# A change to a kernel

A Trainium2 kernel in raw Bass. Each change is traced through the code before it is run; then its result is given, and at the end why.

## The inputs

From the reference program:

~~~python
kernel_name = 'mk_recurrent_d4_jaxref_r8_c3e849'
~~~

The reference program's inputs, by name, type and shape:

~~~text
L0_attn_hidden_states: float32 [16, 256, 128]
L0_attn_alpha: float32 [1, 1, 128]
L0_attn_fc_w: float32 [128, 128]
L0_attn_fc_b: float32 [128]
L0_attn_fc_r_w: float32 [128, 128]
L0_attn_fc_r_b: float32 [128]
L0_attn_fc_i_w: float32 [128, 128]
L0_attn_fc_i_b: float32 [128]
L0_attn_fc_gate_w: float32 [128, 128]
L0_attn_fc_gate_b: float32 [128]
L0_attn_norm_w: float32 [128]
L0_attn_norm2_w: float32 [128]
L0_attn_mlp_gate_w: float32 [384, 128]
L0_attn_mlp_gate_b: float32 [384]
L0_attn_mlp_fc_w: float32 [384, 128]
L0_attn_mlp_fc_b: float32 [384]
L0_attn_out_w: float32 [128, 384]
L0_attn_out_b: float32 [128]
L0_ffn_wqkv: float32 [2, 128, 1536]
L0_ffn_q_scale: float32 [2, 64]
L0_ffn_k_scale: float32 [2, 64]
L0_ffn_wo: float32 [2, 512, 128]
L0_ffn_ln_g: float32 [2, 128]
L0_ffn_ln_b: float32 [2, 128]
L0_ffn_w1: float32 [2, 128, 682]
L0_ffn_b1: float32 [2, 682]
L0_ffn_w2: float32 [2, 341, 128]
L0_ffn_b2: float32 [2, 128]
L1_attn_w_attn: float32 [384, 128]
L1_attn_w_proj: float32 [128, 128]
L1_ffn_Wg: float32 [128, 8]
L1_ffn_bg: float32 [8]
L1_ffn_W1: float32 [8, 128, 512]
L1_ffn_b1: float32 [8, 512]
L1_ffn_W2: float32 [8, 512, 128]
L1_ffn_b2: float32 [8, 128]
L2_attn_Wqa: float32 [128, 64]
L2_attn_Wqb: float32 [64, 128]
L2_attn_Wkva: float32 [128, 32]
L2_attn_Wkvb: float32 [32, 64]
L2_attn_Wout: float32 [128, 128]
L2_attn_bout: float32 [128]
L2_ffn_W1: float32 [512, 128]
L2_ffn_b1: float32 [512]
L2_ffn_W2: float32 [128, 512]
L2_ffn_b2: float32 [128]
L3_attn_W_kv: float32 [128, 32]
L3_attn_g_kv: float32 [32]
L3_attn_W_kdec: float32 [32, 128]
L3_attn_W_vdec: float32 [32, 128]
L3_attn_W_q: float32 [128, 64]
L3_attn_W_qdec: float32 [64, 128]
L3_attn_W_krope: float32 [128, 512]
L3_attn_W_qrope: float32 [64, 512]
L3_attn_W_o: float32 [128, 128]
L3_ffn_w_freq_real: float32 [128, 128]
L3_ffn_w_freq_imag: float32 [128, 128]
L3_ffn_bias: float32 [128]
~~~

## The kernel

This version passes the check below. Parts that the changes do not touch are left out, as marked.

~~~python
from contextlib import ExitStack
import numpy as np
import concourse.bass as bass
from concourse import mybir
ALU = mybir.AluOpType
ACT = mybir.ActivationFunctionType
AX = mybir.AxisListType
F32 = mybir.dt.float32
BF16 = mybir.dt.bfloat16
I32, U32 = mybir.dt.int32, mybir.dt.uint32
P = 128
B, L = 16, 256
N = B * L
TILE = 512
NT = N // TILE
U = 4
H16, D8 = 16, 8
HP = H16 // 2
KEY_LAG, VALUE_ROW, RING = 4, 2, 4
# ... lines 20 to 23 left out
NEXP, EH = 8, 512
# ... lines 25 to 52 left out
    fr = (t[:, None] * inv[None, :]).astype(np.float32).astype(np.float64).T
    base = (half.astype(np.float64) + 0.4 * D64) / (1.4 * D64)
# ... lines 55 to 57 left out
        both = -0.5 * np.concatenate([sign * a, a], 0).T
# ... lines 59 to 63 left out
    fr = np.outer(np.arange(L, dtype=np.float32), inv).astype(np.float32).astype(np.float64)
# ... lines 65 to 69 left out
    fr = np.outer(np.arange(L, dtype=np.float32), inv).astype(np.float32).astype(np.float64)
# ... lines 71 to 89 left out
    rows = np.stack([hi, mid, lo]).reshape(3, -1)
# ... lines 91 to 93 left out
    at, where = 0, {}
# ... lines 95 to 125 left out
        at, width = where[name]
# ... lines 127 to 142 left out
def layer_norm(k, call, src, dst, shift=False, affine=None, gate=None, jobs=()):
    nc, s = k.nc, k.s
    base = call * NT
    cols = lambda t: slice(t * TILE, (t + 1) * TILE)
    places, bank, col = [], 6, 0
# ... lines 148 to 159 left out
        block = ctx.enter_context(nc.Block())
        if shift or gate is not None:
            @block.gpsimd
            def _(pool):
                if shift:
                    rows = hs[64:128, :, :].rearrange("p u (b l) -> p (u b) l", l=L)
                    nc.gpsimd.memset(rows[:, :, 0:1], 0.0).then_inc(s.ln_zero, 1)
                    pool.wait_ge(s.ln_zero, k.shifts + 1)
                for t in range(NT):
                    if shift:
                        pool.wait_ge(s.ln_free, base + t + 1)
                        nc.gpsimd.tensor_copy(hs[0:64, t % U, :], src[0:64, cols(t)]).then_inc(s.ln_copied, 1)
                    else:
                        pool.wait_ge(s.gate_times, gate * NT + t + 1)
                        nc.gpsimd.tensor_tensor(src[:, cols(t)], src[:, cols(t)], k.Y[:, cols(t)], ALU.add
                                                ).then_inc(s.gate_added, 1)
# ... lines 176 to 198 left out
        def _(act):
            if gate is not None:
                for t in range(NT):
                    nc.scalar.activation(k.Y[:, cols(t)], k.Y[:, cols(t)], ACT.Silu).then_inc(s.silu, 1)
            def square(t):
                act.wait_ge(s.ln_centred, base + t + 1)
                nc.scalar.activation(sq[:, t % U, :], k.ps[:, t % U, :], ACT.Square).then_inc(s.ln_squared, 1)
            def rsqrt(t):
                act.wait_ge(s.ln_var, base + t + 1)
                nc.scalar.activation(rs[:, t % U, :], k.ps[:, U + t % U, :], ACT.Abs_reciprocal_sqrt, bias=k.eps5[:, 0:1]
                                     ).then_inc(s.ln_rstd, 1)
            def square_root(t):
                act.wait_ge(s.ln_rstd, base + t + 1)
                nc.scalar.activation(y2[:, t % U, :], rs[:, t % U, :], ACT.Square).then_inc(s.ln_rstd2, 1)
            norm_steps(act, (0, square), (2, rsqrt), (2, square_root))
# ... lines 214 to 250 left out
def rms_norm(k, call, src, dst, weight, rows=P, mean="mean", before=None):
    nc, s = k.nc, k.s
    base = call * NT
    cols = lambda t: slice(t * TILE, (t + 1) * TILE)
# ... lines 255 to 259 left out
        block = ctx.enter_context(nc.Block())
        x = lambda t: k.ps[0:rows, t % U, :] if before else src[:, cols(t)]
        @block.tensor
        def _(pe):
            def product(t):
                if before:
                    pe.wait_ge(s.rms_free, base + t + 1)
                    nc.tensor.matmul(k.ps[0:rows, t % U, :], before[0], before[1][:, cols(t)], start=True, stop=True
                                     ).then_inc(s.rms_product, 1)
            def square_mean(t):
                pe.wait_ge(s.rms_squared, base + t + 1)
                nc.tensor.matmul(k.ps[0:rows, U + t % U, :], k.cf(mean, rows=rows, n=rows), sq[0:rows, t % U, :],
                                 start=True, stop=True).then_inc(s.rms_mean, 1)
            norm_steps(pe, (0, product), (1, square_mean))
        @block.scalar
        def _(act):
            def square(t):
                act.wait_ge(s.rms_free, base + t + 1)
                if before:
                    act.wait_ge(s.rms_product, t + 1)
                nc.scalar.activation(sq[0:rows, t % U, :], x(t), ACT.Square).then_inc(s.rms_squared, 1)
            def rsqrt(t):
                act.wait_ge(s.rms_mean, base + t + 1)
                nc.scalar.activation(rs[0:rows, t % U, :], k.ps[0:rows, U + t % U, :], ACT.Abs_reciprocal_sqrt,
                                     bias=k.eps6[0:rows, 0:1]).then_inc(s.rms_rstd, 1)
            def square_root(t):
                act.wait_ge(s.rms_rstd, base + t + 1)
                nc.scalar.activation(y2[0:rows, t % U, :], rs[0:rows, t % U, :], ACT.Square).then_inc(s.rms_rstd2, 1)
            norm_steps(act, (0, square), (2, rsqrt), (2, square_root))
# ... lines 289 to 304 left out
def double_norm(k, call, rms_call, src, mid, dst, weight, rows=P, mean="mean", before=None, gate=None, jobs=(), load=None, ready=None):
    nc, s, ps = k.nc, k.s, k.ps
    base, rbase = call * NT, rms_call * NT
    cols = lambda t: slice(t * TILE, (t + 1) * TILE)
    places, bank, col = [], 6, 0
# ... lines 310 to 322 left out
        sb = lambda n, shape: ctx.enter_context(nc.sbuf_tensor(f"dn_{n}{call}", shape, F32))
# ... lines 324 to 326 left out
        block = ctx.enter_context(nc.Block())
        if load is not None:
            @block.sync
            def _(sp):
                sp.dma_start(load[0][:], load[1]).then_inc(s.load_late, 16)
        if gate is not None:
            @block.gpsimd
            def _(pool):
                for t in range(NT):
                    pool.wait_ge(s.gate_times, gate * NT + t + 1)
                    nc.gpsimd.tensor_tensor(src[:, cols(t)], src[:, cols(t)], k.Y[:, cols(t)], ALU.add).then_inc(s.gate_added, 1)
# ... lines 338 to 440 left out
def feed_forward(k, call, units, src, chunks, gate_w, gate_b, value_w, value_b, out_w, out_b, resid, dst):
    nc, s = k.nc, k.s
    nch = len(chunks)
    base = call * NT
    RH = 3 if value_w else 4
    with ExitStack() as ctx:
        gl = ctx.enter_context(nc.sbuf_tensor(f"ff_gl{call}", [P, RH, TILE], F32))
        hid = ctx.enter_context(nc.sbuf_tensor(f"ff_hid{call}", [P, RH, TILE], F32))
        block = ctx.enter_context(nc.Block())
# ... lines 450 to 480 left out
        def _(act):
            with act.Fori(0, NT // U) as turn:
                i = turn * U
                for n, (u, c) in enumerate(seq):
                    lo, w = chunks[c]
                    unit = units + i * nch + n
                    act.wait_ge(s.ff_gate, unit + 1)
                    if value_w:
                        act.wait_ge(s.ff_value_used, unit + 1)
                        to = gl[0:w, n % RH, :]
                    else:
                        act.wait_ge(s.ff_hid_used, unit + 1)
                        to = hid[0:w, n % RH, :]
                    g = nc.scalar.activation(to, k.ps[0:w, n % RH, :], ACT.Gelu, bias=gate_b(c, w))
                    g.then_inc(s.ff_gelu, 1)
# ... lines 496 to 523 left out
    XN, S, Y = k.XN, k.S, k.Y
# ... lines 525 to 527 left out
    sp = outer.enter_context(nc.sbuf_tensor("mix_sp", [P, 6], F32))
    with ExitStack() as ctx:
        ig = ctx.enter_context(nc.sbuf_tensor("mix_i", [P, 2, TILE], F32))
        block = ctx.enter_context(nc.Block())
        @block.tensor
        def _(pe):
            with pe.Fori(0, NT // 2) as turn:
                i = turn * 2
                for u in range(2):
                    pe.wait_ge(s.mix_used, i + u + 1)
                    for n, name in enumerate(("fr", "fi", "fc")):
                        nc.tensor.matmul(k.ps[:, 2 * n + u, :], w(name), Hb[:, tok(i + u)], start=True, stop=True
                                         ).then_inc(s.mix_product, 1)
        @block.scalar
        def _(act):
            nc.scalar.activation(sp[:, 0:1], w("alpha"), ACT.Abs).then_inc(s.sp_step, 1)
            act.wait_ge(s.sp_step, 1)
            nc.scalar.activation(sp[:, 1:2], sp[:, 0:1], ACT.Exp, scale=-1.0).then_inc(s.sp_step, 1)
            act.wait_ge(s.sp_step, 2)
            nc.scalar.activation(sp[:, 2:3], sp[:, 1:2], ACT.Ln, bias=k.cf("ones", n=1)).then_inc(s.sp_step, 1)
            with act.Fori(0, NT // 2) as turn:
                i = turn * 2
                for u in range(2):
                    act.wait_ge(s.mix_product, 3 * (i + u) + 2)
                    nc.scalar.activation(R[:, tok(i + u)], k.ps[:, u, :], ACT.Sigmoid, bias=w("fr_b"))
                    nc.scalar.activation(ig[:, u, :], k.ps[:, 2 + u, :], ACT.Sigmoid, bias=w("fi_b")
                                         ).then_inc(s.mix_sigmoid, 1)
        @block.vector
        def _(dve):
            nc.vector.tensor_scalar(sp[:, 3:4], w("alpha"), 0.0, None, ALU.max).then_inc(s.sp_max, 1)
            dve.wait_ge(s.sp_max, 1)
            dve.wait_ge(s.sp_step, 3)
            nc.vector.tensor_tensor(sp[:, 5:6], sp[:, 3:4], sp[:, 2:3], ALU.add).then_inc(s.sp_max, 1)
            dve.wait_ge(s.sp_max, 2)
            nc.vector.tensor_scalar(sp[:, 4:5], sp[:, 5:6], -8.0, None, ALU.mult).then_inc(s.sp_coef, 1)
            with dve.Fori(0, NT // 2) as turn:
                i = turn * 2
                for u in range(2):
                    dve.wait_ge(s.mix_sigmoid, i + u + 1)
                    dve.wait_ge(s.mix_product, 3 * (i + u) + 3)
                    nc.vector.scalar_tensor_tensor(out=Uv[:, tok(i + u)], in0=k.ps[:, 4 + u, :], scalar=w("fc_b"),
                                                   in1=ig[:, u, :], op0=ALU.add, op1=ALU.mult).then_inc(s.mix_used, 1)
# ... lines 570 to 572 left out
        block = ctx.enter_context(nc.Block())
        @block.tensor
        def _(pe):
            for t in range(NT):
                nc.tensor.matmul(k.ps[:, t, :], w("gate"), Hb[:, t * TILE:(t + 1) * TILE], start=True, stop=True
                                 ).then_inc(s.gate_product, 1)
        @block.scalar
        def _(act):
            act.wait_ge(s.sp_coef, 1)
            for c in range(NC):
                cols = slice(c * 2 * TILE, (c + 1) * 2 * TILE)
                nc.scalar.activation(R[:, cols], R[:, cols], ACT.Exp, scale=sp[:, 4:5]).then_inc(s.decay, 1)
            for c in range(NC):
                act.wait_ge(s.decay2, c + 1)
                nc.scalar.activation(a2[:, c, :], a2[:, c, :], ACT.Sqrt, scale=-1.0, bias=k.cf("ones", n=1)
                                     ).then_inc(s.keep, 1)
            for t in range(NT):
                act.wait_ge(s.gate_product, t + 1)
                nc.scalar.activation(GT[:, t * TILE:(t + 1) * TILE], k.ps[:, t, :], ACT.Gelu, bias=w("gate_b")
                                     ).then_inc(s.gate_ready, 1)
        @block.gpsimd
        def _(pool):
            for c in range(NC):
                cols = slice(c * 2 * TILE, (c + 1) * 2 * TILE)
                pool.wait_ge(s.decay, c + 1)
                nc.gpsimd.tensor_tensor(a2[:, c, :], R[:, cols], R[:, cols], ALU.mult).then_inc(s.decay2, 1)
            for t in range(NT):
                cols = slice(t * TILE, (t + 1) * TILE)
                pool.wait_ge(s.gated, t + 1)
                nc.gpsimd.tensor_tensor(Uv[:, cols], Uv[:, cols], XN[:, cols], ALU.add).then_inc(s.hs2, 1)
# ... lines 603 to 623 left out
def every_row(step, tail, slots):
    for i in range(B + tail):
        step(i, i % slots)
def done(i, lag):
    return min(max(i - lag + 1, 0), B) if isinstance(i, int) else i - lag + 1
def live(i, lag):
    return not isinstance(i, int) or 0 <= i - lag < B
LA_GROUPS = 2
def local_attention(k, layer, w, rope, X0, Yd):
    nc, s, ps = k.nc, k.s, k.ps
    row0 = layer * B
    QSLOTS, VSLOTS, MSLOTS = 4, 3, 2
# ... lines 636 to 638 left out
    with ExitStack() as ctx:
        sb = lambda n, shape, dt=F32: ctx.enter_context(nc.sbuf_tensor(f"la{layer}_{n}", shape, dt))
# ... lines 641 to 643 left out
        V = sb("v", [P, VSLOTS, NB, 4, D64])
# ... lines 645 to 667 left out
        block = ctx.enter_context(nc.Block())
# ... lines 669 to 797 left out
                    m = nc.tensor.matmul(ps[:, 1, 0:L], w("wo", c * P, P), oT[:, c, :], start=(c == 0), stop=(c == 3))
# ... lines 799 to 1005 left out
def quad_attention(k, call, scale, stack_rows, rounds, product_at, value_from, value_w, out_w, out_b, make):
    nc, s, ps = k.nc, k.s, k.ps
    slots = 4
    row0 = call * B
    rd0, sd0, md0 = k.rounds, k.stack_dmas, k.max_dmas
    with ExitStack() as ctx:
        sb = lambda n, shape, dt=F32: ctx.enter_context(nc.sbuf_tensor(f"at{call}_{n}", shape, dt))
        a = Core()
        a.row0, a.rd0, a.slots = row0, rd0, slots
# ... lines 1015 to 1017 left out
        SCORE, KEYED, VALUE, BACK = 3, 4, 5, 6
        KEY_LAG, VALUE_LAG = 5, 7
# ... lines 1020 to 1033 left out
        V = sb("v", [P, slots, 2, 8, 64])
# ... lines 1035 to 1046 left out
        block = ctx.enter_context(nc.Block())
# ... lines 1048 to 1101 left out
        def _(pe):
# ... lines 1103 to 1185 left out
            def keyed(i, n, x):
                row, p = KEYED + (x < KEY_LAG), (x - KEY_LAG) % HP
# ... lines 1188 to 1216 left out
            def step(i, n):
                for x in range(HP):
# ... lines 1219 to 1222 left out
                    if x % 2 == 1:
                        row = KEYED + (x < VALUE_LAG)
# ... lines 1225 to 1242 left out
        def _(act):
            a.act_init(act)
            def step(i, n):
                b = row0 + i
                for x in range(HP):
# ... lines 1248 to 1251 left out
                    row = KEYED + (x < KEY_LAG)
# ... lines 1253 to 1264 left out
                    if live(i, VALUE_ROW) and x == 2:
# ... lines 1266 to 1271 left out
                        to = V[:, (n - VALUE_ROW) % slots, :, :, :].rearrange("p q i (s c) -> p (q i s) c", c=32)
                        nc.scalar.copy(to[:, :, 0:D8], ps[:, 0, L:2 * L].rearrange("p (g d) -> p g d", d=D8)
                                       ).then_inc(s.at_vread, 1)
                    if live(i, BACK) and x == 3:
                        act.wait_ge(s.at_out, b - BACK + 1)
                        to = k.S[:, bass.ds((i - BACK) * L, L)]
# ... lines 1278 to 1281 left out
                        m.then_inc(s.at_stored, 1)
# ... lines 1283 to 1287 left out
        def _(dve):
            nc.vector.memset(a.Ks[:], 1.0).then_inc(s.at_zeroed, 1)
            def step(i, n):
                b = row0 + i
                for x in range(HP):
# ... lines 1293 to 1314 left out
                    if live(i, VALUE) and x == 7:
# ... lines 1316 to 1321 left out
                        nc.vector.tensor_tensor(ot[:].rearrange("p q (g s d) -> p (q g) s d", s=2, d=D8),
                                                each[:, :, 0:16].rearrange("p g (s d) -> p g s d", d=D8),
# ... lines 1324 to 1330 stand in the diff
    rd0, sd0, md0 = k.rounds, k.stack_dmas, k.max_dmas
    with ExitStack() as ctx:
        sb = lambda n, shape, dt=F32: ctx.enter_context(nc.sbuf_tensor(f"at{call}_{n}", shape, dt))
        a = Core()
        a.row0, a.rd0, a.slots = row0, rd0, slots
        make(a, sb)
        nm = 2
        last = stack_rows + 1
        xv = sb("xv", [value_from[0], slots, L])
        a.Qs = sb("qs", [P, slots, HP * L], a.dtype)
        a.Ks = sb("ks", [P, slots, HP * L], a.dtype)
        V = sb("v", [P, slots, 4, HP, 32])
# ... lines 1343 to 1355 left out
        KEYED = (((0, 0), (3, 256)), ((1, 0), (2, 192)))
        block = ctx.enter_context(nc.Block())
        @block.sync
        def _(sp):
# ... lines 1360 to 1362 left out
            def step(i, n):
# ... lines 1364 to 1370 left out
                if live(i, 1):
# ... lines 1372 to 1376 left out
                    for dst, src in a.stack_loads(nr):
                        sp.dma_start(dst, src).then_inc(s.at_stacked, 16)
                if live(i, 0):
                    a.wait_parts(sp, i)
                    if live(i, slots):
# ... lines 1382 to 1388 stand in the diff
            nc.gpsimd.memset(V[:], 0.0).then_inc(s.at_init, 1)
            pool.wait_ge(s.at_init, 4 * call + 2)
# ... lines 1391 to 1394 left out
            def step(i, n):
# ... lines 1396 to 1398 left out
                if live(i, VALUE_ROW - 1):
                    if live(i, VALUE_ROW - 1 + slots):
# ... lines 1401 to 1406 stand in the diff
            def earlier(i, x):
                if 6 <= i < B:
                    return
                at_least(pe, s.at_turned, row0 + done(i - (x <= 0), 5))
                at_least(pe, s.at_mt, row0 + done(i - (x <= 1), 3))
                at_least(pe, s.at_stored, row0 + done(i - (x <= 2), 5))
                at_least(pe, s.at_vread, row0 + done(i - (x <= 4), VALUE_ROW))
            def product(i, n, r):
                at_least(pe, s.at_used, rd0 + rounds * i + max(r - 1, 0))
# ... lines 1416 to 1424 left out
            def value_rows(i, n):
                earlier(i, 4)
                pe.wait_ge(s.at_fetched, row0 + done(i, VALUE_ROW))
# ... lines 1428 to 1448 left out
            def output(i):
# ... lines 1450 to 1452 left out
                nc.tensor.matmul(ps[:, 0, 0:L], out_w, oT[:], start=True, stop=True).then_inc(s.at_out, 1)
            def stacks(n, h, e, rows):
                r, c = slice(64 * e, 64 * e + rows), slice(h * L, (h + 1) * L)
                return a.Qs[r, n, c], a.Ks[r, n, c]
            def masks(bank, name, first, apart):
                for c in range(2):
                    for e in range(2):
                        r = slice(64 * e, 64 * e + 64)
                        out = ps[64 * c:64 * c + 64, bank + e, first:first + 2 * apart].rearrange("p (b t) -> p b t", b=2)[:, :, 0:64]
                        rows = k.cb(name, 64 * e, 64)[r, :].unsqueeze(1).to_broadcast([64, 2, 64])
                        m = nc.tensor.matmul(out, k.cb("ident", 64 * e, 64)[r, :], rows, start=False, stop=True,
                                             skip_group_check=True)
# ... lines 1465 to 1470 stand in the diff
                for j, col in SCORED[x % 2]:
                    for c in range(2):
                        for e in range(2):
                            q, kk = stacks(n, x // 2 * 2 + c, e, stack_rows)
# ... lines 1475 to 1492 left out
            def values(i, n, half, blocks):
# ... lines 1494 to 1497 left out
                for j in blocks:
                    unit = 0 if j in (0, 3) else 1
                    col = dict(KEYED[unit])[j]
                    for e in range(2):
                        for g in range(2):
                            to = 32 * (2 * e + g)
# ... lines 1504 to 1508 left out
            def step(i, n):
                for x in range(HP):
                    if live(i, 2):
                        scores(i - 2, (n - 2) % slots, x)
                    row = 3 + (x < KEY_LAG)
# ... lines 1514 to 1521 left out
                    if live(i, 0) and x in product_at:
                        product(i, n, product_at[x])
                    if live(i, VALUE_ROW) and x == 4:
                        value_rows(i, (n - VALUE_ROW) % slots)
                    if live(i, 4) and x == 7:
# ... lines 1527 to 1532 stand in the diff
            a.act_init(act)
            def step(i, n):
                b = row0 + i
                for x in range(HP):
# ... lines 1537 to 1540 left out
                    row = 3 + (x < KEY_LAG)
                    if live(i, row):
# ... lines 1543 to 1558 left out
                    if live(i, VALUE_ROW) and x == 4:
# ... lines 1560 to 1565 left out
                        to = V[:, (n - VALUE_ROW) % slots, :, :, :].rearrange("p j g c -> p (j g) c")
                        for c in range(2):
                            half = slice(64 * c, 64 * c + 64)
# ... lines 1569 to 1574 stand in the diff
            nc.vector.memset(a.Ks[:], 1.0).then_inc(s.at_zeroed, 1)
            def step(i, n):
                b = row0 + i
                for x in range(HP):
                    if live(i, 2):
# ... lines 1580 to 1585 left out
                        for j, col in SCORED[x % 2]:
                            m = nc.vector.tensor_reduce(m2[:, r, j, x // 2:HP:4], ps[:, 2:4, col:col + 64 * (j + 1)], AX.X,
                                                        ALU.max, negate=True)
                        m.then_inc(s.at_max, 1)
                    if live(i, 0):
                        a.vector_round(dve, i, n, x)
# ... lines 1592 to 1601 stand in the diff
                        at_least(dve, s.at_back, b - 4)
                        each = ps[:, 0, :].rearrange("p (g c) -> p g c", c=32)
                        nc.vector.reciprocal(rec[:], each[:, :, 16:18]).then_inc(s.at_rec, 1)
                        dve.wait_ge(s.at_rec, b - 3)
                        wide = [P, 16, 2, D8]
# ... lines 1607 to 1612 stand in the diff
def split_stacks(k, a, sb, name):
    nc, s = k.nc, k.s
# ... lines 1615 to 1617 left out
    scr = nc.dram_tensor(f"scratch_{name}", (a.slots, 9, P, L), BF16)
    def scratch_stores(i):
        to = scr[i % a.slots].rearrange("c p t -> p c t")
        part = a.parts[:, i % 2]
        again = lambda m, times: part[:, m:m + 1, L:2 * L].to_broadcast([P, times, L])
        return [(to[:, 0:3], part[:, :, 0:L]), (to[:, 3:6], again(0, 3)), (to[:, 6:8], again(1, 2)),
# ... lines 1624 to 1634 left out
    def leading(act, i, src):
        at_least(act, s.at_scratch, 64 * (a.row0 + i - 1))
        nc.scalar.copy(a.parts[:, i % 2, 0, :], src).then_inc(s.at_hi, 1)
# ... lines 1638 to 1648 left out
def alibi_attention(k, w, alibi, moe):
    nc, s, ps = k.nc, k.s, k.ps
    def make(a, sb):
# ... lines 1652 to 1663 left out
        def load(sp):
            for j, c, r in parts:
                sp.dma_start(k.Y[r, 0:half], alibi[j][:, c * half:(c + 1) * half]).then_inc(s.alibi_loaded, 16)
# ... lines 1667 to 1675 left out
        def cast(act):
            act.wait_ge(s.alibi_loaded, 64)
            nc.scalar.copy(rows16[:], k.Y[:, 0:half]).then_inc(s.alibi_cast, 1)
# ... lines 1679 to 1683 left out
        def act_round(act, i, n, x):
            if x == 4:
                act.wait_ge(s.at_product, a.rd0 + i + 1)
# ... lines 1687 to 1690 left out
        def vector_round(dve, i, n, x):
            if x == 4:
                a.rest(dve, i, ps[:, 0, :]).then_inc(s.at_res, 1)
                dve.wait_ge(s.at_res, a.row0 + i + 1)
                nc.vector.sem_inc(s.at_used, 1)
        a.vector_round = vector_round
    quad_attention(k, 0, float(1 / np.sqrt(8.0)), 54, 1, {4: (0,)}, (P, k.XN), w("wv"), w("wo"), None, make)
def rope8_attention(k, w, fold):
    nc, s, ps = k.nc, k.s, k.ps
    def make(a, sb):
# ... lines 1701 to 1708 left out
        def vector_round(dve, i, n, x):
            if x in (4, 5):
                r = x - 4
                dve.wait_ge(s.at_product, a.rd0 + 2 * i + r + 1)
                at_least(dve, s.at_sum, 2 * i + r - 1)
                nc.vector.tensor_tensor(ta[:, r, :], ps[:, 0, 0:L], w("cos"), ALU.mult)
                nc.vector.tensor_tensor(tb[:, r, :], ps[:, 0, L:2 * L], w("sin"), ALU.mult).then_inc(s.at_used, 1)
# ... lines 1716 to 1718 left out
        def pool_round(pool, i, n, x):
            if live(i, 0) and x in (5, 6):
                r = x - 5
                pool.wait_ge(s.at_used, a.rd0 + 2 * i + r + 1)
# ... lines 1723 to 1727 left out
        def act_round(act, i, n, x):
            if x == 6:
                act.wait_ge(s.at_sum, 2 * i + 2)
                a.leading(act, i, tq[:].rearrange("p a t -> p (a t)"))
            if x == 7:
# ... lines 1733 to 1739 stand in the diff
        a.dtype = F32
        a.scratched = lambda rows: 64 * a.row0 + 32 * rows
        ta, tb = sb("ta", [P, 2, 2 * L]), sb("tb", [P, 2, 2 * L])
        qk = sb("parts", [P, 2, 5, L])
        scr = nc.dram_tensor("scratch_latent", (a.slots, 2, 5 * P, L), F32)
# ... lines 1745 to 1752 left out
        def wait_parts(sp, i):
            sp.wait_ge(s.at_content, i + 1)
            sp.wait_ge(s.at_sum, 2 * B + 4 * (i + 1))
        a.wait_parts = wait_parts
        def product(i, r):
# ... lines 1758 to 1763 left out
            src = fold[:, P:5 * P] if r < 3 else w("kr")
# ... lines 1765 to 1767 left out
        def act_round(act, i, n, x):
            if x == 2:
                act.wait_ge(s.at_product, a.rd0 + 5 * i + 1)
# ... lines 1771 to 1773 left out
        def vector_round(dve, i, n, x):
            if x == 3:
                dve.wait_ge(s.at_content, i + 1)
                nc.vector.sem_inc(s.at_used, 1)
            p = PRODUCTS.get(x, 0)
            if p > 0:
                c, e = (p - 1) % 2, p % 2
                dve.wait_ge(s.at_product, a.rd0 + 5 * i + p + 1)
# ... lines 1782 to 1786 left out
                nc.vector.tensor_tensor(tb[:, e, L:2 * L], two[:, 0, :], sin[:, L:2 * L], ALU.mult).then_inc(s.at_used, 1)
        a.vector_round = vector_round
        def pool_round(pool, i, n, x):
            p = PRODUCTS.get(x, 0)
            if live(i, 0) and p > 0:
                c, e = (p - 1) % 2, p % 2
                pool.wait_ge(s.at_used, a.rd0 + 5 * i + p + 1)
                if p == 1:
                    at_least(pool, s.at_scratch, a.scratched(i))
# ... lines 1796 to 1802 stand in the diff
    XT = NCH + NEXP - 1
    XN, tokens = k.XN, k.Y
# ... lines 1805 to 1811 left out
    at = sb("at", [P, NCH, NEXP])
# ... lines 1813 to 1821 left out
    tiles = sb("tiles", [P, NEXP])
# ... lines 1823 to 1835 left out
    def sp_step(sp, i, weights):
        if i == 1:
            sp.dma_start(k.w2b[:], weights[1]).then_inc(s.load_moe, 16)
        if i == B - 1:
            sp.wait_ge(s.moe_scattered, 16 * NCH)
            sp.dma_start(k.Y[:], weights[0]).then_inc(s.load_moe, 16)
# ... lines 1842 to 1878 left out
            nc.tensor.matmul(ps[:, 2, n:2 * n], k.cf("before"), flat, start=True, stop=True
                             ).then_inc(s.moe_prefix, 1)
# ... lines 1881 to 1889 left out
    def dve_step(dve, i):
        n = NCH * NEXP
        wide = [P, NCH, NEXP]
        if i == FIRST:
# ... lines 1894 to 1898 left out
            nc.vector.tensor_reduce(best[:], gs[:], AX.X, ALU.max).then_inc(s.moe_hot, 1)
# ... lines 1900 to 1942 left out
def experts(k, g):
    nc, s, ps = k.nc, k.s, k.ps
# ... lines 1945 to 1952 left out
    with ExitStack() as ctx:
        sb = lambda n, shape, dt=F32: ctx.enter_context(nc.sbuf_tensor(f"moe_{n}", shape, dt))
# ... lines 1955 to 1964 left out
        with nc.Block() as block:
            @block.sync
            def _(sp):
                sp.wait_ge(s.moe_scattered, 16 * g.NCH)
                for j in range(2):
                    sp.dma_start(xs[:, cuts[j]:cuts[j + 1], :], g.by_tile(g.sorted_in, cuts[j], cuts[j + 1])
                                 ).then_inc(s.moe_sorted, 16)
                    sp.wait_ge(s.moe_sorted, 16 * (j + 1))
                for lo, hi in ((0, XT - 16), (XT - 16, XT - 4), (XT - 4, XT)):
                    sp.wait_ge(s.moe_stored, hi)
                    sp.dma_start(g.by_tile(sorted_out, lo, hi), ys[:, lo:hi, :]).then_inc(s.moe_kept, 16)
                sp.wait_ge(s.moe_kept, 48)
            @block.gpsimd
            def _(pool):
                pool.wait_ge(s.load_moe, 32)
                pool.wait_ge(s.moe_place, 2)
                for t in range(XT):
                    e = chosen(pool, t)
                    at_least(pool, s.moe_hidden, t - 2)
                    nc.gpsimd.tensor_copy(w1[:, t % 3, :], W1[:, bass.ds(e * EH, EH)]).then_inc(s.moe_fetched, 1)
            @block.tensor
            def _(pe):
# ... lines 1987 to 1989 left out
                def step(i):
                    if has(i, 1):
# ... lines 1992 to 1996 left out
                        for c in range(NHC):
                            mm = nc.tensor.matmul(ps[:, 2 + t % 2, c * P:(c + 1) * P], w1[:, t % 3, c * P:(c + 1) * P],
# ... lines 1999 to 2004 left out
                    if has(i, 3):
# ... lines 2006 to 2008 left out
                        for c in range(NHC):
                            mm = nc.tensor.matmul(ps[:, 6 + t % 2, 0:P], hT[:, t % 2, c * P:(c + 1) * P],
# ... lines 2011 to 2015 left out
            def _(act):
                def step(i):
                    if has(i, 0):
                        act.wait_ge(s.moe_turned, i + 1)
                        at_least(act, s.moe_hidden, i - 1)
                        nc.scalar.copy(xT[:, i % 2, :], ps[:, i % 2, 0:P]).then_inc(s.moe_features, 1)
                    if has(i, 1):
                        t = i - 1
                        act.wait_ge(s.moe_biased, t + 1)
                        at_least(act, s.moe_out, t - 1)
                        nc.scalar.activation(hT[:, t % 2, :], hr[:, t % 2, :], ACT.Relu).then_inc(s.moe_relu, 1)
                for i in range(XT + 1):
                    step(i)
            @block.vector
            def _(dve):
# ... lines 2031 to 2033 left out
                def step(i):
# ... lines 2035 to 2050 left out
def gathered_norm(k, call, g, dst, gate, load, jobs):
    nc, s, ps = k.nc, k.s, k.ps
    base = call * NT
    cols = lambda t: slice(t * TILE, (t + 1) * TILE)
    GR, HALF = 4, NT // 2
    places, bank, col = [], 6, 0
# ... lines 2057 to 2065 left out
    with ExitStack() as ctx:
        sb = lambda n, shape: ctx.enter_context(nc.sbuf_tensor(f"gn_{n}", shape, F32))
        rows = sb("rows", [P, g.NCH, P])
# ... lines 2069 to 2071 left out
        block = ctx.enter_context(nc.Block())
        @block.sync
        def _(sp):
            sp.dma_start(load[0][:], load[1]).then_inc(s.load_late, 16)
        @block.gpsimd
        def _(pool):
            for c in range(g.NCH):
                t = c // GR
                gathered = (s.moe_gathered0, s.moe_gathered1)[t % 2]
                if c % GR == 0:
                    at_least(pool, gathered, 16 * GR * (t // 2))
                nc.gpsimd.indirect_dma_start(rows[:, c, :], None, g.sorted_out,
                                             bass.IndirectOffsetOnAxis(k.place_i[:, c:c + 1], 0)).then_inc(gathered, 16)
        @block.tensor
        def _(pe):
# ... lines 2087 to 2097 left out
            def centre(t):
# ... lines 2099 to 2102 left out
                nc.tensor.matmul(middle(t), k.cf("centre"), k.X[:, cols(t)], start=True, stop=True).then_inc(s.ln_centred, 1)
# ... lines 2104 to 2123 left out
        def _(act):
            def swish(t):
                act.wait_ge(s.moe_back, NT + t + 1)
                nc.scalar.activation(k.Y[:, cols(t)], ps[:, 2 + t % 2, :], ACT.Silu).then_inc(s.silu, 1)
# ... lines 2128 to 2138 left out
            for half in range(2):
                tiles = range(half * HALF, (half + 1) * HALF)
# ... lines 2141 to 2149 left out
        def _(dve):
            def folded():
                dve.wait_ge(s.fold, k.folds)
                for (out, a, b), at in zip(jobs, places):
                    nc.vector.tensor_copy(out, at).then_inc(s.folded, 1)
            def gated(t):
                dve.wait_ge(s.silu, gate * NT + t + 1)
                nc.vector.tensor_tensor(k.Y[:, cols(t)], k.S[:, cols(t)], k.Y[:, cols(t)], ALU.mult).then_inc(s.gate_times, 1)
                dve.wait_ge(s.gate_times, gate * NT + t + 1)
                nc.vector.tensor_tensor(k.X[:, cols(t)], k.X[:, cols(t)], k.Y[:, cols(t)], ALU.add).then_inc(s.gate_added, 1)
# ... lines 2160 to 2170 left out
            for half in range(2):
                tiles = range(half * HALF, (half + 1) * HALF)
# ... lines 2173 to 2178 left out
def ternary(k, call, wt):
    nc, s, ps = k.nc, k.s, k.ps
    n = 512
    with ExitStack() as ctx:
# ... lines 2183 to 2186 left out
        block = ctx.enter_context(nc.Block())
# ... lines 2188 to 2204 left out
            nc.vector.sem_inc(s.tern, 1)
        @block.tensor
# ... lines 2207 to 2257 stand in the diff
        self.load_const = new("load_const")
        self.load_l0a = new("load_l0a")
# ... lines 2260 to 2346 left out
        self.at_used = new("at_used")
# ... lines 2348 to 2363 left out
        self.at_stored = new("at_stored")
# ... lines 2365 to 2400 left out
        self.fold = new("fold")
        self.folded = new("folded")
        self.lin_product = new("lin_product")
        self.silu = new("silu")
        self.gate_times = new("gate_times")
        self.gate_added = new("gate_added")
        self.out_stored = new("out_stored")
def program(nc, x, cast, conf, rope0, alibi_q, alibi_k, l0a, l0f0, l0f1, l1, moe, moeb, l2, l3, out):
    with ExitStack() as ctx:
# ... lines 2410 to 2412 left out
        sb = lambda n, shape, dt=F32: ctx.enter_context(nc.sbuf_tensor(n, shape, dt))
        k.X, k.XN, k.S, k.Y = (sb(n, [P, N]) for n in ("x", "xn", "s", "y"))
# ... lines 2415 to 2418 left out
        k.ps = ctx.enter_context(nc.psum_tensor("ps", [P, 8, TILE], F32))
# ... lines 2420 to 2422 left out
        with stack:
            new = lambda n, shape, dt=F32: stack.enter_context(nc.sbuf_tensor(n, shape, dt))
            f0, f1, r0 = new("w_l0f0", [P, W_L0F[1]]), new("w_l0f1", [P, W_L0F[1]]), new("w_l0t", [P, W_L0T[1]])
            with nc.sbuf_tensor("w_l0a", [P, W_L0A[1]], F32) as a0:
                with nc.Block() as block:
                    @block.sync
                    def _(sp):
                        sp.dma_start(conft[:], conf).then_inc(s.load_const, 16)
                        for t in range(4):
                            cols = slice(t * N // 4, (t + 1) * N // 4)
                            sp.dma_start(k.X[:, cols], x[:, cols]).then_inc(s.load_x, 16)
                        sp.dma_start(raw, cast).then_inc(s.load_const, 16)
                        sp.dma_start(a0[:], l0a).then_inc(s.load_l0a, 16)
                        sp.dma_start(r0[:], rope0).then_inc(s.load_l0f, 16)
                        sp.dma_start(f0[:], l0f0).then_inc(s.load_l0f, 16)
                        sp.dma_start(f1[:], l0f1).then_inc(s.load_l0f, 16)
                        sp.wait_ge(s.load_x, 64)
                    @block.vector
                    def _(dve):
                        nc.vector.memset(k.eps5[:], 1e-5).then_inc(s.credit, 1)
                        nc.vector.memset(k.eps6[:], 1e-6).then_inc(s.credit, 1)
                        nc.vector.sem_inc(s.ln_free, U)
                        nc.vector.sem_inc(s.rms_free, U)
                        nc.vector.sem_inc(s.ff_gelu, CREDIT)
                        nc.vector.sem_inc(s.ff_value_used, CREDIT)
                        nc.vector.sem_inc(s.ff_hid_used, CREDIT)
                        nc.vector.sem_inc(s.ff_out_used, 2)
                        nc.vector.sem_inc(s.mix_used, 2)
                        dve.wait_ge(s.load_const, 32)
                        nc.vector.tensor_copy(castt[:], raw).then_inc(s.credit, 1)
# ... lines 2453 to 2460 left out
                def _(sp):
                    sp.wait_ge(s.load_l0f, 48)
            hid = k.XN
            for layer, t in enumerate((f0, f1)):
                w = pack(t, W_L0F[0])
                src = k.XN if layer == 0 else k.Y
# ... lines 2467 to 2478 left out
                def _(sp):
                    sp.dma_start(t1[:], l1).then_inc(s.load_late, 16)
                    sp.wait_ge(s.load_late, 16)
# ... lines 2482 to 2484 left out
        with ExitStack() as inner:
            t2 = inner.enter_context(nc.sbuf_tensor("w_l2", [P, W_L2[1]], F32))
            fold = inner.enter_context(nc.sbuf_tensor("l2_fold", [P, 5, P], F32))
            w2 = pack(t2, W_L2[0])
            qa, kva = w2("qaT", rows=64), w2("kvaT", rows=32)
            gathered_norm(k, 4, k.moe, k.XN, 1, (t2, l2),
                          jobs=[(fold[:, 0, :], qa, w2("qb", rows=64)), (fold[:, 1, :], qa, w2("qbr", rows=64)),
                                (fold[:, 2, :], kva, w2("kb", rows=32)), (fold[:, 3, :], kva, w2("kbr", rows=32)),
                                (fold[:, 4, :], kva, w2("vb", rows=32))])
            rope8_attention(k, w2, fold)
            ternary(k, 0, w2("f1"))
            ternary(k, 1, w2("f2"))
            feed_forward(k, 3, NT * 9, k.XN, [(c * P, P) for c in range(4)], lambda lo, n: w2("f1", lo, n),
                         lambda c, n: w2("f1b", c, 1), None, None, lambda c, n: w2("f2", c * P, P), w2("f2b"), None, k.Y)
        with ExitStack() as inner:
            t3 = inner.enter_context(nc.sbuf_tensor("w_l3", [P, W_L3[1]], F32))
            fold = inner.enter_context(nc.sbuf_tensor("l3_fold", [P, 5 * P], F32))
            w3 = pack(t3, W_L3[0])
            qa = w3("qT", rows=64)
# ... lines 2504 to 2517 stand in the diff
        at, n = where[0][name]
        a = np.asarray(a)
        a = a.reshape(a.shape[0], -1)
        assert a.shape[1] == n, (name, a.shape, n)
        packed[:a.shape[0], at:at + n] = a
    return packed
def chunked(a, rows=P):
    return a.reshape(-1, rows, a.shape[1]).transpose(1, 0, 2).reshape(rows, -1)
# ... lines 2526 to 2528 left out
    out, at = [], 0
# ... lines 2530 to 2533 left out
def kernel(**inputs):
# ... lines 2535 to 2583 left out
    packs["l3"] = lay(W_L3, wkv=a["W_kv"], gkv=col(a["g_kv"]), kd=a["W_kdec"][:, DH], vd=a["W_vdec"][:, BLOCK_V], qT=a["W_q"].T,
                      qd=a["W_qdec"][:, DH], qr=a["W_qrope"][:, dh32], kr=a["W_krope"][:, dh32], wo=a["W_o"][BLOCK_O, :],
                      fr=f["w_freq_real"], fi=f["w_freq_imag"], fb=col(f["bias"]),
# ... lines 2587 to 2593 left out
~~~

## The check

Each version is built for the chip and then run in the instruction-level simulator with its race detector on. The run must end, and the outputs must be finite and agree with the reference within bounds. A version can fail by a data race, a semaphore race, a deadlock, NaN or inf, wrong values, a read of memory that it has not written, or a refusal by the build. The simulator fills memory that was never written with NaN and refuses most reads of bytes that still belong to an earlier tile.

## Change 1, to the kernel above

~~~diff
--- before.py
+++ after.py
@@ -1324,7 +1324,7 @@
                                                 rec[:].unsqueeze(3).to_broadcast(wide), ALU.mult).then_inc(s.at_divided, 1)
                 a.dve_side(dve, i)
             every_row(step, BACK, slots)
-def row_attention(k, call, scale, stack_rows, rounds, product_at, value_from, value_w, out_w, out_b, make):
+def row_attention(k, call, scale, stack_rows, rounds, product_at, value_from, value_w, out_w, make):
     nc, s, ps = k.nc, k.s, k.ps
     slots = 3
     row0 = call * B
@@ -1382,7 +1382,10 @@
                         at_least(sp, s.at_stacked, 16 * (sd0 + nst * (i - slots + 1)))
                     for dst, src in a.scratch_stores(n):
                         sp.dma_start(dst, src).then_inc(s.at_scratch, 16)
-            every_row(step, 5, slots)
+                if live(i, 6):
+                    a.store_row(sp, i - 6)
+            every_row(step, 6, slots)
+            sp.wait_ge(s.out_stored, 16 * B)
         @block.gpsimd
         def _(pool):
             nc.gpsimd.memset(m2[:], 0.0).then_inc(s.at_init, 1)
@@ -1401,6 +1404,8 @@
                         at_least(pool, s.at_vprod, row0 + r - slots + 1)
                     nc.gpsimd.tensor_copy(xv[:, nr, :], value_from[1][0:value_from[0], bass.ds(r * L, L)]
                                           ).then_inc(s.at_fetched, 1)
+                if live(i, 5):
+                    a.add_row(pool, i - 5)
             every_row(step, 5, slots)
         @block.tensor
         def _(pe):
@@ -1465,6 +1470,8 @@
                 return m
             def scores(i, n, x):
                 u = HP * (row0 + i) + x
+                if i == 0 and x == 0:
+                    a.linear_read(pe)
                 if x == 0:
                     pe.wait_ge(s.at_stacked, 16 * (sd0 + nst * (i + 1)))
                 at_least(pe, s.at_max, u)
@@ -1527,6 +1534,8 @@
                         turn(i)
                     if live(i, 4) and x in VALUES:
                         values(i - 4, (n - 4) % slots, *VALUES[x])
+                if i == 1:
+                    a.linear(pe)
             every_row(step, 5, slots)
         @block.scalar
         def _(act):
@@ -1569,6 +1578,8 @@
                             m = nc.scalar.copy(to[half, :, D8 * c:D8 * (c + 1)],
                                                ps[half, 0, 0:L].rearrange("p (g d) -> p g d", d=D8))
                         m.then_inc(s.at_vread, 1)
+                if i == 1:
+                    a.gates(act)
             every_row(step, 5, slots)
         @block.vector
         def _(dve):
@@ -1592,10 +1603,7 @@
                     if live(i, 5) and x == 2:
                         dve.wait_ge(s.at_out, b - 4)
                         to = k.S[:, bass.ds((i - 5) * L, L)]
-                        if out_b is None:
-                            m = nc.vector.tensor_copy(to, ps[:, 0, 0:L])
-                        else:
-                            m = nc.vector.tensor_scalar(to, ps[:, 0, 0:L], out_b, None, ALU.add)
+                        m = nc.vector.tensor_tensor(to, ps[:, 0, 0:L], to, ALU.mult)
                         m.then_inc(s.at_stored, 1)
                     if live(i, 4) and x == 7:
                         dve.wait_ge(s.at_turn, b - 3)
@@ -1607,6 +1615,8 @@
                         nc.vector.tensor_tensor(ot[:].rearrange("p q (g s d) -> p (q g) s d", s=2, d=D8),
                                                 each[:, :, 0:16].rearrange("p g (s d) -> p g s d", d=D8),
                                                 rec[:].unsqueeze(3).to_broadcast(wide), ALU.mult).then_inc(s.at_divided, 1)
+                if i == 1:
+                    a.fold_copies(dve)
             every_row(step, 5, slots)
 def nothing(*_):
     pass
@@ -1733,7 +1743,7 @@
                 a.middle(act, i)
         a.act_round = act_round
     quad_attention(k, 1, float(D8 ** -0.5), 48, 2, {4: (0,), 5: (1,)}, (P, k.XN), fold[:, 4, :], w("wo"), w("bo"), make)
-def latent_attention(k, w, fold, kvn):
+def latent_attention(k, w, fold, kvn, out):
     nc, s, ps = k.nc, k.s, k.ps
     PRODUCTS = {2: 0, 3: 1, 5: 2, 6: 3, 7: 4}
     def make(a, sb):
@@ -1796,7 +1806,53 @@
                 nc.gpsimd.tensor_tensor(qk[:, (p - 1) // 2, 1 + c:4 + c:2, :], ta[:, e, :].rearrange("p (a t) -> p a t", a=2),
                                         tb[:, e, :].rearrange("p (a t) -> p a t", a=2), ALU.add).then_inc(s.at_sum, 1)
         a.pool_round = pool_round
-    row_attention(k, 2, float(40.0 ** -0.5), 40, 5, PRODUCTS, (32, kvn), w("vd", rows=32), w("wo"), None, make)
+        AT, M = sb("at", [P, 2, P]), sb("m", [P, P])
+        folds = k.folds
+        k.folds += 3
+        tiles = [6, 7, 1, 4, 5, 6, 7, 1]
+        GATES = 3 * NT
+        def linear(pe):
+            for j, pairs in enumerate(((("fr", "dc"), ("fi", "ds")), (("fi", "dc"), ("fr", "dsn")))):
+                for e, (one, other) in enumerate(pairs):
+                    m = nc.tensor.matmul(ps[:, 2 + j, 0:P], w(one), w(other), start=(e == 0), stop=(e == 1))
+                m.then_inc(s.fold, 1)
+            pe.wait_ge(s.folded, folds + 2)
+            for e, other in enumerate(("dcm", "dsm")):
+                m = nc.tensor.matmul(ps[:, 7, 0:P], AT[:, e, :], w(other), start=(e == 0), stop=(e == 1))
+            m.then_inc(s.fold, 1)
+            pe.wait_ge(s.folded, folds + 3)
+            pe.wait_ge(s.at_used, a.rd0 + 5 * 2)
+            for t in range(NT):
+                if t >= 5:
+                    pe.wait_ge(s.silu, GATES + t - 4)
+                nc.tensor.matmul(ps[:, tiles[t], :], M[:], k.XN[:, t * TILE:(t + 1) * TILE], start=True, stop=True
+                                 ).then_inc(s.lin_product, 1)
+        def linear_read(pe):
+            pe.wait_ge(s.silu, GATES + NT)
+        a.linear, a.linear_read = linear, linear_read
+        def fold_copies(dve):
+            for j in range(2):
+                dve.wait_ge(s.fold, folds + j + 1)
+                nc.vector.tensor_copy(AT[:, j, :], ps[:, 2 + j, 0:P]).then_inc(s.folded, 1)
+            dve.wait_ge(s.fold, folds + 3)
+            nc.vector.tensor_copy(M[:], ps[:, 7, 0:P]).then_inc(s.folded, 1)
+        a.fold_copies = fold_copies
+        def gates(act):
+            for t in range(NT):
+                act.wait_ge(s.lin_product, t + 1)
+                nc.scalar.activation(k.S[:, t * TILE:(t + 1) * TILE], ps[:, tiles[t], :], ACT.Silu, bias=w("fb")
+                                     ).then_inc(s.silu, 1)
+        a.gates = gates
+        def add_row(pool, r):
+            row = slice(r * L, (r + 1) * L)
+            pool.wait_ge(s.at_stored, a.row0 + r + 1)
+            nc.gpsimd.tensor_tensor(k.X[:, row], k.X[:, row], k.S[:, row], ALU.add).then_inc(s.gate_added, 1)
+        a.add_row = add_row
+        def store_row(sp, r):
+            sp.wait_ge(s.gate_added, GATES + r + 1)
+            sp.dma_start(out[:, r * L:(r + 1) * L], k.X[:, r * L:(r + 1) * L]).then_inc(s.out_stored, 16)
+        a.store_row = store_row
+    row_attention(k, 2, float(40.0 ** -0.5), 40, 5, PRODUCTS, (32, kvn), w("vd", rows=32), w("wo"), make)
 def routing(k, w, sb):
     nc, s, ps = k.nc, k.s, k.ps
     NCH = N // P
@@ -2207,51 +2263,6 @@
         def _(pe):
             pe.wait_ge(s.tern, 8 * call + 1)
             nc.tensor.matmul(ps[:, 0, 0:1], k.cf("mean"), part[:, 0:1], start=True, stop=True).then_inc(s.tern_mean, 1)
-def fold_products(k, sem, jobs):
-    nc, ps = k.nc, k.ps
-    done = k.folds
-    k.folds += len(jobs)
-    with nc.Block() as block:
-        @block.tensor
-        def _(pe):
-            for j, (out, pairs) in enumerate(jobs):
-                m, n = out.shape[0], out.shape[-1]
-                for e, (a, b) in enumerate(pairs):
-                    mm = nc.tensor.matmul(ps[0:m, j, 0:n], a, b, start=(e == 0), stop=(e == len(pairs) - 1))
-                mm.then_inc(k.s.fold, 1)
-        @block.vector
-        def _(dve):
-            for j, (out, pairs) in enumerate(jobs):
-                m, n = out.shape[0], out.shape[-1]
-                dve.wait_ge(k.s.fold, done + j + 1)
-                nc.vector.tensor_copy(out, ps[0:m, j, 0:n]).then_inc(k.s.folded, 1)
-def gated_linear(k, call, weight, bias, src, out):
-    nc, s, ps = k.nc, k.s, k.ps
-    base = call * NT
-    cols = lambda t: slice(t * TILE, (t + 1) * TILE)
-    with nc.Block() as block:
-        @block.tensor
-        def _(pe):
-            for t in range(NT):
-                nc.tensor.matmul(ps[:, t, :], weight, src[:, cols(t)], start=True, stop=True).then_inc(s.lin_product, 1)
-        @block.scalar
-        def _(act):
-            for t in range(NT):
-                act.wait_ge(s.lin_product, t + 1)
-                nc.scalar.activation(k.Y[:, cols(t)], ps[:, t, :], ACT.Silu, bias=bias).then_inc(s.silu, 1)
-        @block.vector
-        def _(dve):
-            for t in range(NT):
-                dve.wait_ge(s.silu, base + t + 1)
-                nc.vector.tensor_tensor(k.Y[:, cols(t)], k.S[:, cols(t)], k.Y[:, cols(t)], ALU.mult).then_inc(s.gate_times, 1)
-                dve.wait_ge(s.gate_times, base + t + 1)
-                nc.vector.tensor_tensor(k.X[:, cols(t)], k.X[:, cols(t)], k.Y[:, cols(t)], ALU.add).then_inc(s.gate_added, 1)
-        @block.sync
-        def _(sp):
-            for t in range(NT):
-                sp.wait_ge(s.gate_added, base + t + 1)
-                sp.dma_start(out[:, cols(t)], k.X[:, cols(t)]).then_inc(s.out_stored, 16)
-            sp.wait_ge(s.out_stored, 16 * NT)
 class Signals:
     def __init__(self, new):
         self.load_x = new("load_x")
@@ -2504,14 +2515,7 @@
             double_norm(k, 5, 2, k.X, k.XN, k.Y, w3("gkv", rows=32), rows=32, mean="mean32", before=w3("wkv"), gate=2,
                         jobs=[(fold[:, 0:P], qa, w3("qd", rows=64)), (fold[:, P:5 * P], qa, w3("qr", rows=64))],
                         load=(t3, l3))
-            latent_attention(k, w3, fold, k.Y)
-            with ExitStack() as dft:
-                AT = dft.enter_context(nc.sbuf_tensor("dft_at", [P, 2, P], F32))
-                M = dft.enter_context(nc.sbuf_tensor("dft_m", [P, P], F32))
-                fold_products(k, None, [(AT[:, 0, :], [(w3("fr"), w3("dc")), (w3("fi"), w3("ds"))]),
-                                        (AT[:, 1, :], [(w3("fi"), w3("dc")), (w3("fr"), w3("dsn"))])])
-                fold_products(k, None, [(M[:], [(AT[:, 0, :], w3("dcm")), (AT[:, 1, :], w3("dsm"))])])
-                gated_linear(k, 3, M[:], w3("fb"), k.XN, out)
+            latent_attention(k, w3, fold, k.Y, out)
 def lay(where, **parts):
     packed = np.zeros((P, where[1]), np.float32)
     for name, a in parts.items():
~~~

### Trace

1. Hunks in diff order.
- `row_attention` signature: drops `out_b`.
- sync: `store_row(sp, i - 6)`, tail 5 to 6, final wait `out_stored >= 16 * B`.
- gpsimd: `add_row(pool, i - 5)` on `k.X`, `k.S`, `gate_added`.
- `scores`: `linear_read` at row 0, x 0 (wait on `silu`).
- PE, ACT, DVE: `linear`, `gates`, `fold_copies` at the end of step 1.
- DVE output: multiply into `k.S` in place of a copy or bias add.
- `latent_attention`: takes `out`; new `AT` [P,2,P], `M` [P,P]; banks 2, 3, 7 for the fold and `tiles = [6, 7, 1, 4, 5, 6, 7, 1]`; semaphores `fold`, `folded`, `lin_product`, `silu`, `gate_added`, `out_stored`.
- `fold_products` and `gated_linear` removed, with their calls.

2. Arguments. The new call passes `k, 2, scale, 40, 5, PRODUCTS, (32, kvn), w("vd"), w("wo"), make`: ten values for ten parameters. The other two printed attention calls go to `quad_attention`, whose signature keeps `out_b`. `out_b` in `row_attention` appears only in the removed branch. Closed.

3. Counts at entry. `NT` is 8, so `GATES` is 24. The removed call used `base = call * NT` with call 3, also 24, for both `silu` and `gate_added`. `lin_product` was waited at `t + 1` from zero and still is. `folds = k.folds` is taken in `make`, after `double_norm` has added its jobs; the removed code took it after the same call, and nothing printed between adds to it. Is `folded` also equal to `folds` there? It had no printed wait before. `gathered_norm` increments it once per job and the removed `fold_products` once per job; the copies inside `layer_norm` and `double_norm` are left out. The printed lines agree with one per job.

4. The fold by hand. At the end of step 1 PE writes bank 2 (fold+1) and bank 3 (fold+2). DVE waits for `folds + 1`, copies bank 2; waits for `folds + 2`, copies bank 3. PE waits for `folded >= folds + 2`, then reads `AT` and writes bank 7 (fold+3). DVE copies `M` (folded+3), and PE waits for that before `M[:]` becomes the stationary operand. Both new tiles are thus written before their reads. DVE reads bank 2 while PE may write bank 3: different banks. The operands `w("fr")`, `w("dc")` and the rest are in the tile loaded in `double_norm`, the tile that also supplies `w("wo")` and `w("kr")`.

5. Are banks 2, 3 and 7 free at that point? In steps 0 and 1 scores need `live(i, 2)`, value rows need `live(i, VALUE_ROW)` with 2, keyed work has `row` of 3 or 4, and turns are at lag 4. Only `product` runs. Its banks are in left-out lines; products overlap scores in steady state, and scores are read from `ps[:, 2:4, ...]`, which argues against 2 and 3. Bank 1 is first rewritten by tile t=2, after `pe.wait_ge(s.at_used, a.rd0 + 5 * 2)`. Each row gives five `at_used`: one from x==3 and four from rounds 1 to 4. That wait therefore covers the consumers of rows 0 and 1. Bank 7 is written before it, and nothing printed puts a product there.

6. The eight tiles. t=0..4 write banks 6, 7, 1, 4, 5. Bank 7 at t=1 follows `folded + 3`, so DVE has read M's product. t=5 writes bank 6 after `silu >= 25`, and tile 0 was the first of the eight. t=6 writes bank 7 after 26, t=7 bank 1 after 27. Each reuse waits for precisely the ACT read of the prior content. ACT waits for `lin_product` t+1 before each read. Each output is 512 fp32, one bank, as the Trainium skill requires of one matmul.

7. Could a later matmul strike a bank that ACT still reads? PE's step 2 begins with `scores(0, ...)` at x=0, where `linear_read` waits for `silu >= 32`, all eight tiles read. Every subsequent PE write is behind this wait on PE's own queue. Banks 2 and 3 were released earlier by `folded`. Closed.

Do old written-bits matter, since `masks` uses `start=False`? Each group of matmuls in `linear` opens with `start=True` and sets bits as ordinary preceding matmuls do; row 1's scores already follow other scores in the same banks. The opening score flags are left out, so nothing printed lets the entry state decide.

8. `k.S`. ACT writes all 4096 columns in `gates`; DVE reads and rewrites row r: `tensor_tensor(to, ps[:, 0, 0:L], to, ALU.mult)`. DVE has no direct `silu` wait. Is it ordered? DVE waits for `at_out` of row r, incremented by a PE matmul issued after PE's `silu >= 32`. The chain ACT, PE, DVE covers all rows. Operands: one PSUM input, one SBUF input, output exactly aligned on the second input; the skill allows at most one PSUM tensor input on VectorE. The value is attention times Silu, the same product as formerly formed into `k.Y`.

The move from `k.Y` to `k.S` is necessary: `kvn` is `k.Y`, still fetched by GpSimd. `k.XN`, read by `linear`, has no printed writer in this block.

9. `add_row`. GpSimd waits for `at_stored >= row0 + r + 1`, then X += S on row r; all SBUF, legal there. Pool runs i=0..20, so r=0..15. `gate_added` reaches 24 + 16. `store_row` waits for `24 + r + 1`. Row 0: 25; row 7: 32; row 15: 40. All increments here are from GpSimd in queue order. No later instruction touches the same X row. SP runs i=0..21, so rows 0..15 go out; sixteen DMAs at 16 give 256, the final wait `16 * 16`. Complete.

10. Cycles. At step 1: PE in `linear` needs DVE to end step 1; DVE's rounds need row 1's products, already issued by PE, and Pool's sums of row 1. Pool at p==1 needs `scratched(1)`, row 0's two stores, issued by SP at step 0 from row 0's sums. ACT reaches `gates` after row 1's round. None needs PE's step 2. Closed.

Middle trip, SP i=8: it loads stacks of row 7, stores scratch row 8, then waits for row 2's addition. That is at Pool step 7, after `pool_round` of row 7, and needs DVE step 7 and PE step 7. PE step 7 scores row 5, whose stack load SP issued at step 6. Pool step 7 needs scratch through row 6, also SP step 6. Every dependency lies at SP step 7 or earlier, so the wait is satisfiable. Pool's own wait at step 7 is for row 2, stored by DVE at step 7, x 2, earlier than the products in `ta` and `tb` that Pool has already consumed from that step.

Last: SP i=21 waits for row 15, which Pool adds at i=20, DVE stores at i=20. Closed.

11. Space and names. `AT` and `M` add 1024 + 512 = 1536 bytes per partition while attention's tiles are live; the total cannot be formed because lines 1343-1355 are left out. Names become `at2_at` and `at2_m`; no printed `sb` call in this function uses either. Removed blocks: their waits on `gate_times`, `gate_added` and `out_stored` go with them; no later wait depends on them.

12. Weighing. No fault is established. The riskiest new access is the in-place multiply on `k.S`, closed by `pe.wait_ge(s.silu, GATES + NT)` ahead of every `at_out`. Remaining doubt rests on the `folded` count, product banks and space in omitted lines. The forecast is a pass.

Verdict before the run: it passes the check (chance of passing: 82 in 100).

### Result

The version passed the check. It also gave the right result on a Trainium2 chip.

## Why change 1 passed

A near version failed with a data race:

~~~text
PsumBankConflict: PSUM bank conflict (core 0): DVE READ(ps) and the earlier PE WRITE(ps) both use PSUM bank 2, partitions 0-31, and nothing orders them: the earlier instruction is PE instruction #15322 and engine DVE is only synchronized with PE instructions through #15320.
Prior Instruction I-34933 :  PE Matmult out=[dt.float32@ps_set+1152:[[4096, 128], [1, 128]]] in=[dt.float32@w_l3_set+4001:[[4642, 128], [1, 128]], dt.float32@w_l3_set+4385:[[4642, 128], [1, 128]]] start_tensor_calc=False stop_tensor_calc=True tile_size=(128, 128) tile_position=(0, 0)  update:S[fold]++1
[cut]
~~~

From that version to this one:

~~~diff
--- before.py
+++ after.py
@@ -1815,9 +1815,9 @@
             for j, pairs in enumerate(((("fr", "dc"), ("fi", "ds")), (("fi", "dc"), ("fr", "dsn")))):
                 for e, (one, other) in enumerate(pairs):
-                    m = nc.tensor.matmul(ps[:, 2, j * P:(j + 1) * P], w(one), w(other), start=(e == 0), stop=(e == 1))
+                    m = nc.tensor.matmul(ps[:, 2 + j, 0:P], w(one), w(other), start=(e == 0), stop=(e == 1))
                 m.then_inc(s.fold, 1)
             pe.wait_ge(s.folded, folds + 2)
             for e, other in enumerate(("dcm", "dsm")):
-                m = nc.tensor.matmul(ps[:, 3, 0:P], AT[:, e, :], w(other), start=(e == 0), stop=(e == 1))
+                m = nc.tensor.matmul(ps[:, 7, 0:P], AT[:, e, :], w(other), start=(e == 0), stop=(e == 1))
             m.then_inc(s.fold, 1)
             pe.wait_ge(s.folded, folds + 3)
@@ -1825,5 +1825,5 @@
             for t in range(NT):
                 if t >= 5:
-                    pe.wait_ge(s.silu, GATES + (t - 4 if tiles[t] in (6, 7, 1) else t))
+                    pe.wait_ge(s.silu, GATES + t - 4)
                 nc.tensor.matmul(ps[:, tiles[t], :], M[:], k.XN[:, t * TILE:(t + 1) * TILE], start=True, stop=True
                                  ).then_inc(s.lin_product, 1)
@@ -1834,7 +1834,7 @@
             for j in range(2):
                 dve.wait_ge(s.fold, folds + j + 1)
-                nc.vector.tensor_copy(AT[:, j, :], ps[:, 2, j * P:(j + 1) * P]).then_inc(s.folded, 1)
+                nc.vector.tensor_copy(AT[:, j, :], ps[:, 2 + j, 0:P]).then_inc(s.folded, 1)
             dve.wait_ge(s.fold, folds + 3)
-            nc.vector.tensor_copy(M[:], ps[:, 3, 0:P]).then_inc(s.folded, 1)
+            nc.vector.tensor_copy(M[:], ps[:, 7, 0:P]).then_inc(s.folded, 1)
         a.fold_copies = fold_copies
         def gates(act):
~~~

The easiest place to break was the fold on PE and DVE. PE writes the first product, increments `s.fold`, and starts the second at once; DVE waits only for `folds + j + 1`, so at j=0 it reads the first product while PE may be writing the second. What keeps this right is `ps[:, 2 + j, 0:P]`: the two products lie in different banks.

In the near version both lay in bank 2, at `j * P:(j + 1) * P`. The message names a DVE read and a PE write in bank 2, partitions 0-31, with DVE synchronized only through #15320 while the writer is #15322. The writer closes its group and updates `S[fold]`, and its output offset 1152 is 2 * 512 + 128, column 128 of bank 2, so it is the second matmul of j=1 against the copy of j=0. Disjoint columns do not help: the PSUM page has two engines collide on bank × quadrant, whatever the address. That rule decides the case, from the skill page and the message alike.

The third product moved to bank 7, which tile t=1 reuses only after `pe.wait_ge(s.folded, folds + 3)`. Banks 6, 7 and 1 are reused at t=5, 6, 7 after `GATES + t - 4`, that is 25, 26, 27: tiles 0, 1, 2 read. Row 0's scores wait for `GATES + NT`, 32, before banks 2 and 3 or any other are touched again.

The trace in hindsight. The forecast was right. Step 4 decided it: "DVE reads bank 2 while PE may write bank 3: different banks." The near version's run confirms that this is the live hazard.

Step 5's bank claims rest on left-out `product` lines; the pass settles them for the simulated run. Its five `at_used` per row recount correctly: one at x==3, four for p=1 to 4. Steps 6, 8 and 9 also recount: waits 25, 26, 27; 32; 40; and 256.

Step 3's equality of `folded` and `folds` and step 11's space and names rested on left-out lines; the pass settles both. Step 7's opening score flags were unseen as well.

To carry over. When one engine writes several PSUM products and another copies each as soon as its own increment arrives, check that a product still being written lies in a different bank (or quadrant) from the one being read; disjoint columns of one bank do not suffice.
